# A change to a kernel

A Trainium2 kernel in Tile for eight cores. Each change is traced through the code before it is run; then its result is given, and at the end why.

## The inputs

From the reference program:

~~~python
kernel_name = 'mk_conv_attn_hybrid_d2_conv_nchw384_r4_2e5aeb'
~~~

The reference program's inputs, by name, type and shape, before any split over the cores:

~~~text
x: bfloat16 [32, 96, 32, 32]
L0_conv_qkv_w: bfloat16 [96, 288]
L0_conv_proj_w: bfloat16 [96, 96]
L0_conv_proj_b: bfloat16 [96]
L0_conv_ln_g: bfloat16 [96]
L0_conv_ln_b: bfloat16 [96]
L0_conv_fc1_w: bfloat16 [96, 384]
L0_conv_fc1_b: bfloat16 [384]
L0_conv_fc2_w: bfloat16 [384, 96]
L0_conv_fc2_b: bfloat16 [96]
L1_attn_Wk: bfloat16 [96, 96]
L1_attn_Wq: bfloat16 [96, 96]
L1_attn_Wv: bfloat16 [96, 96]
L1_attn_Wp: bfloat16 [96, 96]
L1_attn_bp: bfloat16 [96]
L1_ffn_W1: bfloat16 [384, 96]
L1_ffn_b1: bfloat16 [384]
L1_ffn_W2: bfloat16 [96, 384]
L1_ffn_b2: bfloat16 [96]
~~~

## The kernel

This version passes the check below. Parts that the changes do not touch are left out, as marked.

~~~python
import math
import concourse.bass as bass
from concourse import mybir
from concourse.masks import make_identity
AF = mybir.ActivationFunctionType
ALU = mybir.AluOpType
AX = mybir.AxisListType
BF = mybir.dt.bfloat16
F32 = mybir.dt.float32
ET = mybir.EngineType
C = 96
L = 1024
NW = 4
G8 = [list(range(8))]
# ... lines 15 to 17 left out
def blocks(nc, t, bs, val, dtype_fill=0.0):
    n = t.shape[1] // bs
    nc.gpsimd.memset(t, val)
    v = t.rearrange("p (n b) -> p n b", b=bs)
    nc.gpsimd.affine_select(out=v, in_=v, pattern=[[-bs, n], [0, bs]], compare_op=ALU.is_ge, fill=0.0, base=0, channel_multiplier=1)
    nc.gpsimd.affine_select(out=v, in_=v, pattern=[[bs, n], [0, bs]], compare_op=ALU.is_ge, fill=0.0, base=bs - 1, channel_multiplier=-1)
def bins():
    return [
        [(0, 0, 512)],
        [(0, 512, 512)],
        [(1, 128, 512)],
        [(2, 256, 512)],
        [(1, 640, 384), (3, 384, 128)],
        [(2, 768, 256), (6, 768, 256)],
        [(3, 512, 512)],
        [(4, 512, 512)],
        [(5, 640, 384), (7, 896, 128)],
    ]
def kernel(tc, ins, outs):
    nc = tc.nc
    out = outs[0]
    pid = nc.sync.partition_id()
    with (
        tc.sbuf_pool(name="cst", bufs=1) as cst,
        tc.sbuf_pool(name="wk", bufs=2) as wk,
        tc.sbuf_pool(name="w1", bufs=1) as w1,
        tc.sbuf_pool(name="sm", bufs=3) as sm,
        tc.sbuf_pool(name="pt", bufs=6) as ptp,
# ... lines 46 to 52 stand in the diff
class Kern:
    def __init__(self, tc, nc, ins, out, pid, cst, wk, w1, sm, ptp, mp, sp, opp):
        self.__dict__.update(locals())
        self.S = {}
    def mtile(self, shape, dt=F32):
        t = self.mp.tile([128, 512] if dt == F32 else [128, 1024], dt, name="mps", tag="m")
        return t
    def consts0(self):
        nc, cst, ins = self.nc, self.cst, self.ins
        self.x = []
        xv = ins["x"].rearrange("b c h w -> b c (h w)")
        for w in range(NW):
            t = cst.tile([C, L], BF, name=f"x{w}")
            self.x.append(t)
        nc.sync.dma_start(self.x[0][:], xv[bass.ds(self.pid, 1)].rearrange("b c f -> (b c) f"))
        def load(name, shape, src, eng=nc.sync):
            t = cst.tile(shape, BF, name=name)
            eng.dma_start(t[:], src)
            return t
        self.qkvw = load("qkvw", [C, 288], ins["L0_conv_qkv_w"][:, :])
        self.fc1w = load("fc1w", [C, 384], ins["L0_conv_fc1_w"][:, :], nc.gpsimd)
# ... lines 74 to 80 stand in the diff
        for w in range(1, NW):
            nc.sync.dma_start(self.x[w][:], xv[bass.ds(self.pid + 8 * w, 1)].rearrange("b c f -> (b c) f"))
        wqkv = cst.tile([C, 3, C], BF, name="wqkv")
        for i, n in enumerate(["L1_attn_Wq", "L1_attn_Wk", "L1_attn_Wv"]):
            nc.sync.dma_start(wqkv[:, i, :], ins[n][:, :])
        self.wqkv = wqkv
        self.wp = load("wp", [C, C], ins["L1_attn_Wp"][:, :])
        self.w1r = load("w1r", [76, 5, C], ins["L1_ffn_W1"][0:380, :].rearrange("(g r) c -> r g c", g=5))
        self.w2r = load("w2r", [C, 384], ins["L1_ffn_W2"][:, :])
# ... lines 90 to 96 stand in the diff
        blocks(nc, self.gnm[:], 3, 1.0 / 3)
        self.hm = cst.tile([C, C], F32, name="hm")
        blocks(nc, self.hm[:], 12, 2.0 / math.pi)
        self.onec = cst.tile([128, 1], BF, name="onec")
        nc.vector.memset(self.onec[:], 1.0)
        self.cen = cst.tile([C, C], F32, name="cen")
        nc.gpsimd.memset(self.cen[:], -1.0 / C)
        nc.gpsimd.affine_select(out=self.cen[:], in_=self.cen[:], pattern=[[-1, C]], compare_op=ALU.not_equal, fill=1.0 - 1.0 / C, base=0, channel_multiplier=1)
    def consts1(self):
# ... lines 106 to 112 stand in the diff
        p = self.mtile(None)
        nc.tensor.matmul(p[:C, 0:384], self.cen[:], fc1g[:], start=True, stop=True)
        self.fc1c = cst.tile([C, 384], BF, name="fc1c")
        V.tensor_copy(self.fc1c[:], p[:C, 0:384])
        p = self.mtile(None)
        for k in range(3):
            nc.tensor.matmul(p[:, k : k + 1], self.fc1w[:, 128 * k : 128 * k + 128], self.vecs[:, 1:2], start=True, stop=True, skip_group_check=True)
        nc.tensor.matmul(p[:C, 4:5], self.projw[:], self.vecs[:, 2:3], start=True, stop=True, skip_group_check=True)
        self.fb = cst.tile([128, 4], F32, name="fb")
        V.tensor_tensor(self.fb[:, 0:3], p[:, 0:3], self.fc1b[:], ALU.add)
        self.b0 = cst.tile([C, 1], F32, name="b0")
        V.tensor_tensor(self.b0[:], p[:C, 4:5], vf[:, 3:4], ALU.add)
        p = self.mtile(None, BF)
# ... lines 126 to 128 left out
        p = self.mtile(None, BF)
# ... lines 130 to 133 left out
        p = self.mtile(None)
        for k in range(3):
            nc.tensor.matmul(p[:, C * k : C * k + C], f2T[:, 128 * k : 128 * k + 128], self.projw[:], start=True, stop=True, skip_group_check=True)
        self.w2p = cst.tile([128, 3, C], BF, name="w2p")
        V.tensor_copy(self.w2p[:].rearrange("p a b -> p (a b)"), p[:, 0:288])
    def consts2(self):
        nc, cst = self.nc, self.cst
        V = nc.vector
        wf = cst.tile([C, 288], F32, name="wf")
        V.tensor_copy(wf[:], self.wqkv[:].rearrange("p a b -> p (a b)"))
        p = self.mtile(None)
        nc.tensor.matmul(p[:C, 0:288], self.cen[:], wf[:], start=True, stop=True)
        self.wpad = cst.tile([C, 2, 2, 6, 32], BF, name="wpad")
        nc.gpsimd.memset(self.wpad[:].rearrange("p a b c d -> p (a b c d)"), 0.0)
        for a in range(2):
            for r in range(2):
# ... lines 150 to 163 stand in the diff
            nc.gpsimd.memset(t[:].rearrange("p a b -> p (a b)"), 1.0)
            self.vp.append(t)
    def consts3(self):
        nc, cst = self.nc, self.cst
        V = nc.vector
        self.identf = cst.tile([128, 128], F32, name="identf")
        V.tensor_copy(self.identf[:], self.ident[:])
        rs = cst.tile([76, 5], F32, name="rs")
        V.tensor_reduce(rs[:], self.w1r[:], AX.X, ALU.add)
        o76 = cst.tile([76, 76], F32, name="o76")
        nc.gpsimd.memset(o76[:], -1.0 / (76 * 96))
        p = self.mtile(None)
# ... lines 176 to 179 left out
        for g in range(5):
            nc.scalar.activation(s1[:, g, :], self.w1r[:, g, :], AF.Sign, bias=nm[:, g : g + 1])
        cm = cst.tile([76, 5], F32, name="cm")
        V.tensor_reduce(cm[:], s1[:], AX.X, ALU.add)
        V.tensor_scalar(cm[:], cm[:], 1.0 / C, None, ALU.mult)
        s1c = cst.tile([76, 5, C], BF, name="s1c")
        V.tensor_tensor(s1c[:], s1[:], cm[:].unsqueeze(2).broadcast_to([76, 5, C]), ALU.subtract)
        p = self.mtile(None, BF)
        for g in range(5):
            nc.tensor.transpose(p[:C, 76 * g : 76 * g + 76], s1c[:, g, :], self.ident[:76, :76])
        V.tensor_copy(self.w1c[0:C, 0:380], p[:C, 0:380])
        yield
        rs2 = cst.tile([C, 1], F32, name="rs2")
        V.tensor_reduce(rs2[:], self.w2r[:], AX.X, ALU.add)
        b19 = cst.tile([C, C], F32, name="b19")
        nc.gpsimd.memset(b19[:, 95:96], 0.0)
        blocks(nc, b19[:, 0:95], 19, -1.0 / (19 * 384))
        p = self.mtile(None)
        nc.tensor.matmul(p[:C, 0:1], b19[:], rs2[:], start=True, stop=True)
        nm2 = cst.tile([C, 1], F32, name="nm2")
        V.tensor_copy(nm2[:], p[:C, 0:1])
        s2 = cst.tile([C, 384], BF, name="s2")
        nc.scalar.activation(s2[:], self.w2r[:], AF.Sign, bias=nm2[:])
        self.w2t = cst.tile([128, 3, C], BF, name="w2t")
        p = self.mtile(None, BF)
        for k in range(3):
            nc.tensor.transpose(p[:, C * k : C * k + C], s2[:, 128 * k : 128 * k + 128], self.ident[:C, :C])
# ... lines 207 to 214 stand in the diff
        for w in range(NW):
            t = cst.tile([97, L], BF, name=f"tn2_{w}")
            nc.gpsimd.memset(t[96:97, :], 1.0)
            self.tn2.append(t)
        gm = cst.tile([32, 32], F32, name="gm")
        nc.gpsimd.memset(gm[:, 30:32], 0.0)
        blocks(nc, gm[:, 0:30], 6, 1.0)
        gd = nc.dram_tensor("gmask_d", [32, 32], F32)
        nc.sync.dma_start(gd[:, :], gm[:])
        self.gmask = cst.tile([128, 4, 32], F32, name="gmask")
        gv = gd[:, :].rearrange("(w c) n -> c w n", c=8)
        nc.sync.dma_start(self.gmask[:], gv[bass.ds(self.pid, 1)].broadcast_to([128, 4, 32]))
        self.valid = cst.tile([128, 4], F32, name="valid")
        V.tensor_reduce(self.valid[:], self.gmask[:], AX.X, ALU.max)
        self.G = []
        for i in range(2):
            t = cst.tile([1, 32], F32, name=f"G{i}")
# ... lines 232 to 267 stand in the diff
        V = nc.vector
        x = self.x[w]
        st = sm.tile([C, 2, 6], F32, name="gst", tag="gst")
        for n in range(2):
            V.bn_stats(st[:, n, :], x[:, 512 * n : 512 * n + 512])
        mv = sm.tile([C, 2], F32, name="gmv", tag="gmv")
        V.bn_aggr(mv[:], st[:].rearrange("p a b -> p (a b)"))
        V.scalar_tensor_tensor(mv[:, 1:2], mv[:, 0:1], mv[:, 0:1], mv[:, 1:2], ALU.mult, ALU.add)
        yield
        p = self.mtile(None)
        nc.tensor.matmul(p[:C, 0:2], self.gnm[:], mv[:], start=True, stop=True)
        g = sm.tile([C, 2], F32, name="gg", tag="gg")
        V.tensor_copy(g[:], p[:C, 0:2])
        nv = sm.tile([C, 1], F32, name="gnv", tag="gnv")
        V.scalar_tensor_tensor(nv[:], g[:, 0:1], g[:, 0:1], g[:, 1:2], ALU.mult, ALU.subtract)
        V.tensor_scalar(nv[:], nv[:], -1.0, 0.0, ALU.mult, ALU.max)
        V.tensor_scalar(nv[:], nv[:], 1e-5, None, ALU.add)
        yield
        lv = sm.tile([C, 1], F32, name="glv", tag="glv")
        nc.scalar.activation(lv[:], nv[:], AF.Ln)
        r = sm.tile([C, 1], F32, name="gr", tag="gr")
        nc.scalar.activation(r[:], lv[:], AF.Exp, scale=-0.5)
        xs = self.wk.tile([C, L], BF, name="xs", tag="xs")
        V.tensor_scalar(xs[:], x[:], g[:, 0:1], r[:], ALU.subtract, ALU.mult)
        self.S["xs", w] = xs
        yield
# ... lines 294 to 316 stand in the diff
        yield
        ln = sm.tile([128, 8, 16], F32, name="nln", tag="nln")
        nc.scalar.activation(ln[:], n2[:], AF.Ln)
        qn = sm.tile([128, 8, 8], F32, name="qn", tag="qn")
        rk = sm.tile([128, 8, 8], F32, name="rk", tag="rk")
        nc.scalar.activation(rk[:], ln[:, :, 8:16], AF.Exp, scale=-0.5)
        nc.scalar.activation(qn[:], ln[:, :, 0:8], AF.Exp, scale=0.5)
        yield
        kn = self.w1.tile([128, 8, C], BF, name="kn", tag="kn")
        vq = self.w1.tile([128, 8, C], BF, name="vq", tag="vq")
        def bc(t):
            return t[:].unsqueeze(3).broadcast_to([128, 8, 8, 12])
        for t, src, r in ((kn, qkv[:, :, 96:192], rk), (vq, qkv[:, :, 192:288], qn)):
            for i in range(0, 8, 4):
                P.tensor_tensor(
                    t[:, i : i + 4, :].rearrange("p t (h d) -> p (t h) d", d=12),
                    src[:, i : i + 4, :].rearrange("p t (h d) -> p t h d", d=12),
                    r[:, i : i + 4, :].unsqueeze(3).broadcast_to([128, 4, 8, 12]),
                    ALU.mult,
                )
        yield
        p = self.mtile(None)
        for i in range(8):
            nc.tensor.matmul(p[:C, 0:C], kn[:, i, :], qkv[:, i, 192:288], start=(i == 0), stop=(i == 7))
        abd = sm.tile([C, C], BF, name="abd", tag="abd")
        V.tensor_tensor(abd[:], p[:C, 0:C], self.hm[:], ALU.mult)
        p = self.mtile(None)
        nc.tensor.matmul(p[:C, 0:C], self.wqT[:], abd[:], start=True, stop=True)
        M = sm.tile([C, C], BF, name="Mq", tag="Mq")
        V.tensor_copy(M[:], p[:C, 0:C])
        yield
        o = self.w1.tile([128, 8, C], BF, name="o0", tag="o0")
        osq = self.w1.tile([128, 8, C], BF, name="osq", tag="osq")
        on2 = sm.tile([128, 8, 8], F32, name="on2", tag="on2")
        for n in range(2):
            p = self.mtile(None)
            for i in range(4):
                j = 4 * n + i
                nc.tensor.matmul(p[:, C * i : C * i + C], xs[:, 128 * j : 128 * j + 128], M[:], start=True, stop=True, skip_group_check=True)
            sl = slice(4 * n, 4 * n + 4)
            V.tensor_tensor(o[:, sl, :], p[:, 0:384].rearrange("p (a b) -> p a b", b=C), vq[:, sl, :], ALU.add)
            P.tensor_tensor(osq[:, sl, :], o[:, sl, :], o[:, sl, :], ALU.mult)
            V.tensor_reduce(on2[:, sl, :], osq[:, sl, :].rearrange("p t (h d) -> p (t h) d", d=12), AX.X, ALU.add)
            yield
        ln2 = sm.tile([128, 8, 8], F32, name="oln", tag="oln")
        nc.scalar.activation(ln2[:], on2[:], AF.Ln)
        ro = sm.tile([128, 8, 8], F32, name="ro", tag="ro")
        nc.scalar.activation(ro[:], ln2[:], AF.Exp, scale=-0.5)
        oh = self.w1.tile([128, 8, C], BF, name="oh", tag="oh")
        yield
        for i in range(0, 8, 4):
            P.tensor_tensor(
                oh[:, i : i + 4, :].rearrange("p t (h d) -> p (t h) d", d=12),
                o[:, i : i + 4, :].rearrange("p t (h d) -> p t h d", d=12),
                ro[:, i : i + 4, :].unsqueeze(3).broadcast_to([128, 4, 8, 12]),
                ALU.mult,
            )
        yield
        p = self.mtile(None, BF)
        for i in range(8):
            nc.tensor.transpose(p[:C, 128 * i : 128 * i + 128], oh[:, i, :], self.ident[:])
# ... lines 378 to 394 stand in the diff
    def l0b(self, w):
        nc = self.nc
        V = nc.vector
        hs, oT = self.S["hs", w], self.S["oT", w]
        x1 = self.cst.tile([C, L], BF, name=f"x1_{w}")
        for n in range(2):
            sl = slice(512 * n, 512 * n + 512)
            p = self.mtile(None)
            nc.tensor.matmul(p[:C, :], self.projw[:], oT[:, sl], start=True, stop=False)
            for k in range(3):
                nc.tensor.matmul(p[:C, :], self.w2p[:, k, :], hs[:, k, sl], start=False, stop=(k == 2))
            V.scalar_tensor_tensor(x1[:, sl], p[:C, :], self.b0[:], self.x[w][:, sl], ALU.add, ALU.add)
            yield
        self.S["x1", w] = x1
    def pre(self, w):
        nc, wk = self.nc, self.wk
# ... lines 411 to 418 stand in the diff
            for i in range(4):
                j = 4 * n + i
                nc.tensor.matmul(p[:, C * i : C * i + C], tn[:, 128 * j : 128 * j + 128], self.wv[:], start=True, stop=True, skip_group_check=True)
            V.tensor_copy(vt[:, 4 * n : 4 * n + 4, :], p[:, 0:384].rearrange("p (a b) -> p a b", b=C))
            yield
        vd = nc.dram_tensor(f"vd{w}", [6144, 16], BF)
        nc.sync.dma_start(vd[:, :].rearrange("(i p j) d -> p i (j d)", p=128, j=6), vt[:])
        vp = self.vp[w % 2]
        nc.sync.dma_start(vp[:, :, 0:16], vd[:, :].rearrange("(b p) d -> p b d", p=128))
        yield
        res = []
        for a in range(2):
            dst = wk.tile([C, L], BF, name="qk%d" % a, tag="qk%d" % a)
            for n in range(2):
                p = self.mtile(None)
                first = [True] * 3
                for j in range(6):
                    for r in range(2):
                        for g in range(3):
                            h = 2 * g + r
                            lo, hi = 1024 * h + 512 * n, 1024 * h + 512 * n + 512
                            t0 = -((j - lo) // 6)
                            t1 = -((j - hi) // 6)
                            p0 = 6 * t0 + j - lo
                            cnt = t1 - t0
                            nc.tensor.matmul(
                                p[32 * g : 32 * g + 32, p0 : p0 + 6 * (cnt - 1) + 1 : 6],
                                self.wpad[:, a, r, j, :],
                                tn[:, t0:t1],
                                start=first[g],
                                stop=(j == 5 and r == 1),
                                skip_group_check=True,
                            )
                            first[g] = False
# ... lines 453 to 541 stand in the diff
        od = nc.dram_tensor(f"od{w}", [6144, 16], BF)
        nc.sync.dma_start(od[:, :].rearrange("(b p) d -> p b d", p=128), self.S["op", w][:])
        ot = wk.tile([128, 8, C], BF, name="otok", tag="otok")
        nc.sync.dma_start(ot[:], od[:, :].rearrange("(i p j) d -> p i (j d)", p=128, j=6))
        for _ in range(4):
            yield
        p = self.mtile(None, BF)
        for i in range(8):
            nc.tensor.transpose(p[:C, 128 * i : 128 * i + 128], ot[:, i, :], self.ident[:])
        oT = wk.tile([C, L], BF, name="oT1", tag="oT")
        V.tensor_copy(oT[:], p[:C, :])
        yield
        t2 = self.cst.tile([C, L], BF, name=f"t2_{w}")
        for n in range(2):
            sl = slice(512 * n, 512 * n + 512)
            p = self.mtile(None)
            nc.tensor.matmul(p[:C, :], self.wp[:], oT[:, sl], start=True, stop=True)
            V.scalar_tensor_tensor(t2[:, sl], p[:C, :], self.vf[:, 4:5], self.S["x1", w][:, sl], ALU.add, ALU.add)
            yield
        self.S["t2", w] = t2
    def exch(self, mx, parts, which, w):
        nc, sm, tc = self.nc, self.sm, self.tc
        V = nc.vector
        p = self.mtile(None)
        nc.tensor.transpose(p[0:1, 0:parts], mx[0:parts, 0:1], self.identf[0:parts, 0:parts])
        m = self.cst.tile([1, 1], F32, name=f"xm{which}{w}")
        V.tensor_reduce(m[:], p[0:1, 0:parts], AX.X, ALU.max)
        g = self.cst.tile([1, 8], F32, name=f"xg{which}{w}")
        with tc.collective(replica_groups=G8, shared_outs=[g[:]], sems=1) as cc:
            (recv,) = cc.sems
            inc = cc.remote_dma_broadcast_einops(g[:], m[:], remote_sem=recv, repeat="R p f -> S p (R f)")
            cc.wait_inc(recv, inc, acquire=[g[:]])
        self.S["g", which, w] = g
    def gamma(self, which, w):
        nc, sm = self.nc, self.sm
        V = nc.vector
        lo, hi = {0: (0, 1), 1: (0, 2), 2: (1, 2), 3: (3, 3)}[w]
        G = self.G[which]
        for v in range(lo, hi + 1):
            if ("cp", which, v) not in self.S:
                V.tensor_copy(G[:, 8 * v : 8 * v + 8], self.S["g", which, v][:])
                self.S["cp", which, v] = 1
        n = 8 * (hi - lo + 1)
        p = self.mtile(None)
        nc.tensor.matmul(p[:, 0:n], self.ones_f[:], G[:, 8 * lo : 8 * hi + 8], start=True, stop=True)
        t = sm.tile([128, 32], F32, name="gt", tag="gt")
        V.tensor_tensor(t[:, 0:n], p[:, 0:n], self.gmask[:, w, 8 * lo : 8 * hi + 8], ALU.mult)
        g = sm.tile([128, 4], F32, name="gk", tag="gk")
        V.tensor_reduce(g[:, 0:1], t[:, 0:n], AX.X, ALU.max)
        V.tensor_scalar(g[:, 1:2], g[:, 0:1], 1e-5, None, ALU.add)
        V.tensor_scalar(g[:, 0:1], g[:, 0:1], 1e-30, None, ALU.max)
        V.reciprocal(g[:, 2:4], g[:, 0:2])
        V.tensor_scalar(g[:, 2:3], g[:, 2:3], 128.0 - 1e-5, None, ALU.mult)
        V.tensor_scalar(g[:, 3:4], g[:, 3:4], 128.0, None, ALU.mult)
        k = self.cst.tile([128, 1], F32, name=f"k{which}{w}")
        V.tensor_tensor(k[:], g[:, 2:3], g[:, 3:4], ALU.min)
        V.tensor_tensor(k[:], k[:], self.valid[:, w : w + 1], ALU.mult)
        return k
    def ffa(self, w):
        nc, sm = self.nc, self.sm
# ... lines 602 to 609 stand in the diff
                p = self.mtile(None)
                nc.tensor.matmul(p[:], self.w1c[:, 128 * k : 128 * k + 128], tn2[:, 512 * n : 512 * n + 512], start=True, stop=True)
                V.tensor_reduce(mx[:, 2 * k + n : 2 * k + n + 1], p[:], AX.X, ALU.max, apply_absolute_value=True)
            yield
        V.tensor_reduce(mx[:, 6:7], mx[:, 0:6], AX.X, ALU.max)
        self.exch(mx[:, 6:7], 128, 0, w)
        yield
    def ffg(self, w):
        nc = self.nc
# ... lines 619 to 628 stand in the diff
        V = nc.vector
        h = self.S["h", w]
        y = self.cst.tile([C, L], F32, name=f"y{w}")
        mx = sm.tile([128, 8], F32, name="mx2", tag="mx")
        for n in range(2):
# ... lines 634 to 643 stand in the diff
        self.S["y", w] = y
        yield
    def ffc(self, w):
        nc, tc = self.nc, self.tc
        V = nc.vector
        k2 = self.gamma(1, w)
        yield
        fin = self.wk.tile([C, L], BF, name="fin", tag="fin")
        V.scalar_tensor_tensor(fin[:], self.S["y", w][:], k2[:C, :], self.S["t2", w][:], ALU.mult, ALU.add)
        yield
        every = self.w1.tile([C, 8, L], BF, name="every", tag="every")
        with tc.collective(replica_groups=G8, shared_outs=[every[:]], sems=1) as cc:
            (recv,) = cc.sems
            inc = cc.remote_dma_broadcast_einops(every[:], fin[:], remote_sem=recv, repeat="R p f -> S p R f")
            cc.wait_inc(recv, inc, acquire=[every[:]])
        nc.sync.dma_start(self.out[8 * w : 8 * w + 8].rearrange("b c h w -> c b (h w)"), every[:])
        yield
    def one(self, f, *a):
        f(*a)
        yield
# ... lines 664 to 709 stand in the diff
~~~

## The check

Each version is built for the chip and then run in the instruction-level simulator with its race detector on. The run must end, and the outputs must be finite and agree with the reference within bounds. A version can fail by a data race, a semaphore race, a deadlock, NaN or inf, wrong values, a read of memory that it has not written, or a refusal by the build. The simulator fills memory that was never written with NaN and refuses most reads of bytes that still belong to an earlier tile. Tile gives a tile its slot at its first write; tiles of one tag take their slots in the order in which the code first writes them, while other ready work may be reordered; a deadlock over slots is found when the kernel is built.

## Change 1, to the kernel above

~~~diff
--- before.py
+++ after.py
@@ -46,7 +46,7 @@
         tc.psum_pool(name="mp", bufs=3) as mp,
         tc.psum_pool(name="sp", bufs=2) as sp,
         tc.psum_pool(name="op", bufs=1) as opp,
-        tc.manual_schedule(engines={ET.Activation}),
+        tc.manual_schedule(engines={ET.Activation, ET.PE, ET.DVE, ET.Pool}),
     ):
         K = Kern(tc, nc, ins, out, pid, cst, wk, w1, sm, ptp, mp, sp, opp)
         K.build()
@@ -74,7 +74,7 @@
         self.fc2w = load("fc2w", [128, 3, C], ins["L0_conv_fc2_w"].rearrange("(k p) c -> p k c", p=128), nc.gpsimd)
         self.projw = load("projw", [C, C], ins["L0_conv_proj_w"][:, :], nc.gpsimd)
         vecs = cst.tile([C, 8], BF, name="vecs")
-        for i, n in enumerate(["L0_conv_ln_g", "L0_conv_ln_b", "L0_conv_fc2_b", "L0_conv_proj_b", "L1_attn_bp"]):
+        for i, n in enumerate(["L0_conv_ln_g", "L0_conv_ln_b", "L0_conv_fc2_b", "L0_conv_proj_b", "L1_attn_bp", "L1_ffn_b2"]):
             nc.gpsimd.dma_start(vecs[:, i : i + 1], ins[n].rearrange("(c o) -> c o", o=1))
         self.fc1b = load("fc1b", [128, 3], ins["L0_conv_fc1_b"].rearrange("(k p) -> p k", p=128), nc.gpsimd)
         self.vecs = vecs
@@ -90,7 +90,6 @@
         self.w1c = cst.tile([97, 384], BF, name="w1c")
         nc.vector.memset(self.w1c[:], 0.0)
         nc.sync.dma_start(self.w1c[96:97, :], ins["L1_ffn_b1"].rearrange("(o n) -> o n", o=1))
-        self.b2row = load("b2row", [1, C], ins["L1_ffn_b2"].rearrange("(o n) -> o n", o=1))
         self.ident = cst.tile([128, 128], BF, name="ident")
         make_identity(nc, self.ident[:])
         self.gnm = cst.tile([C, C], F32, name="gnm")
@@ -106,7 +105,7 @@
         nc, cst = self.nc, self.cst
         V = nc.vector
         vf = cst.tile([C, 8], F32, name="vf")
-        V.tensor_copy(vf[:, 0:5], self.vecs[:, 0:5])
+        V.tensor_copy(vf[:, 0:6], self.vecs[:, 0:6])
         self.vf = vf
         fc1g = cst.tile([C, 384], F32, name="fc1g")
         V.tensor_scalar(fc1g[:], self.fc1w[:], vf[:, 0:1], None, ALU.mult)
@@ -150,14 +149,10 @@
                 V.tensor_copy(self.wpad[:, a, r, :, 16 * r : 16 * r + 16], p[:C, 96 * a : 96 * a + 96].rearrange("p (j d) -> p j d", d=16))
         self.wv = cst.tile([C, C], BF, name="wv")
         V.tensor_copy(self.wv[:], p[:C, 192:288])
-        self.par = cst.tile([C, 2], F32, name="par")
         pm = cst.tile([C, C], F32, name="pm")
-        nc.gpsimd.memset(pm[:], 1.0)
-        v = pm[:].rearrange("p (n b) -> p n b", b=32)
-        nc.gpsimd.affine_select(out=v, in_=v, pattern=[[-32, 3], [0, 32]], compare_op=ALU.is_ge, fill=0.0, base=0, channel_multiplier=1)
-        nc.gpsimd.affine_select(out=v, in_=v, pattern=[[32, 3], [0, 32]], compare_op=ALU.is_ge, fill=0.0, base=15, channel_multiplier=-1)
-        V.tensor_reduce(self.par[:, 0:1], pm[:], AX.X, ALU.max)
-        V.tensor_scalar(self.par[:, 1:2], self.par[:, 0:1], -1.0, 1.0, ALU.mult, ALU.add)
+        blocks(nc, pm[:], 16, 1.0)
+        self.hsel = cst.tile([C, 6], F32, name="hsel")
+        V.tensor_reduce(self.hsel[:], pm[:].rearrange("p (h d) -> p h d", d=16), AX.X, ALU.max)
         self.vp = []
         for i in range(2):
             t = cst.tile([128, 48, 17], BF, name=f"vp{i}")
@@ -207,8 +202,6 @@
         V.tensor_copy(self.w2t[:].rearrange("p a b -> p (a b)"), p[:, 0:288])
         nc.vector.memset(self.w2t[:, :, 95:96], 0.0)
         yield
-        self.ones_bf = cst.tile([1, 512], BF, name="ones_bf")
-        V.memset(self.ones_bf[:], 1.0)
         self.ones_f = cst.tile([1, 128], F32, name="ones_f")
         V.memset(self.ones_f[:], 1.0)
         self.tn2 = []
@@ -232,36 +225,51 @@
             V.memset(t[:], 0.0)
             self.G.append(t)
         yield
-    def lnstats(self, src, eps, tag, sq_eng):
+    def lnstats(self, src, eps, dst, mode):
         nc, sm, wk = self.nc, self.sm, self.wk
         V = nc.vector
         sq = wk.tile([C, L], BF, name="lnsq", tag="lnsq")
-        sq_eng.tensor_tensor(sq[:], src[:], src[:], ALU.mult)
+        eng = V if mode == 0 else nc.gpsimd
+        for n in range(2):
+            sl = slice(512 * n, 512 * n + 512)
+            eng.tensor_tensor(sq[:, sl], src[:, sl], src[:, sl], ALU.mult)
+        yield
+        if mode:
+            yield
         p = self.mtile(None)
         for i in range(8):
             nc.tensor.matmul(p[:, i : i + 1], src[:, 128 * i : 128 * i + 128], self.onec[:C, :], start=True, stop=True, skip_group_check=True)
         for i in range(8):
             nc.tensor.matmul(p[:, 8 + i : 9 + i], sq[:, 128 * i : 128 * i + 128], self.onec[:C, :], start=True, stop=True, skip_group_check=True)
-        yield
         m = sm.tile([128, 16], F32, name="lnm", tag="lnm")
         V.tensor_scalar(m[:], p[:, 0:16], 1.0 / C, None, ALU.mult)
-        mm = sm.tile([128, 8], F32, name="lnmm", tag="lnmm")
-        V.tensor_tensor(mm[:], m[:, 0:8], m[:, 0:8], ALU.mult)
         var = sm.tile([128, 8], F32, name="lnv", tag="lnv")
-        V.tensor_tensor(var[:], m[:, 8:16], mm[:], ALU.subtract)
+        V.tensor_tensor(var[:], m[:, 0:8], m[:, 0:8], ALU.mult)
+        V.tensor_tensor(var[:], m[:, 8:16], var[:], ALU.subtract)
         V.tensor_scalar(var[:], var[:], 0.0, eps, ALU.max, ALU.add)
         yield
         lv = sm.tile([128, 8], F32, name="lnl", tag="lnl")
         nc.scalar.activation(lv[:], var[:], AF.Ln)
         r = sm.tile([128, 8], BF, name="lnr", tag="lnr")
         nc.scalar.activation(r[:], lv[:], AF.Exp, scale=-0.5)
+        if mode:
+            self.nd = getattr(self, "nd", 0) + 1
+            rd = nc.dram_tensor(f"rstd{self.nd}", [1, L], BF)
+            nc.sync.dma_start(rd[:, :].rearrange("o (i p) -> p (o i)", p=128), r[:])
+            bc = wk.tile([C, L], BF, name="lnbc", tag="lnbc")
+            nc.sync.dma_start(bc[:], rd[:, :].broadcast_to([C, L]))
+            for _ in range(4):
+                yield
+            V.tensor_tensor(dst[0:C, :], src[:], bc[:], ALU.mult)
+            yield
+            return
         yield
         for n in range(2):
             p = self.mtile(None)
             for i in range(4):
                 j = 4 * n + i
                 nc.tensor.matmul(p[:C, 128 * i : 128 * i + 128], r[:, j : j + 1].broadcast_to([128, C]), self.ident[:], start=True, stop=True, skip_group_check=True)
-            V.tensor_tensor(self.lnout[0:C, 512 * n : 512 * n + 512], src[:, 512 * n : 512 * n + 512], p[:C, :], ALU.mult)
+            V.tensor_tensor(dst[0:C, 512 * n : 512 * n + 512], src[:, 512 * n : 512 * n + 512], p[:C, :], ALU.mult)
             yield
     def gn(self, w):
         nc, sm = self.nc, self.sm
@@ -294,23 +302,18 @@
     def l0a(self, w):
         nc, sm, wk = self.nc, self.sm, self.wk
         V, P = nc.vector, nc.gpsimd
-        yield from self.gn(w)
         xs = self.S["xs", w]
-        qkv = wk.tile([128, 8, 288], BF, name="qkv", tag="qkv")
+        qkv = self.w1.tile([128, 8, 288], BF, name="qkv", tag="qkv")
         for i in range(8):
             p = self.mtile(None)
             nc.tensor.matmul(p[:, 0:288], xs[:, 128 * i : 128 * i + 128], self.qkvw[:], start=True, stop=True)
             V.tensor_copy(qkv[:, i, :], p[:, 0:288])
             if i % 2:
                 yield
-        xr = wk.tile([C, L], BF, name="xr", tag="xr")
-        self.lnout = xr
-        gen = self.lnstats(xs, 1e-5, "a", P)
         sq = self.w1.tile([128, 8, 192], BF, name="sqk", tag="sqk")
         for h in range(2):
             P.tensor_tensor(sq[:, 4 * h : 4 * h + 4, :], qkv[:, 4 * h : 4 * h + 4, 0:192], qkv[:, 4 * h : 4 * h + 4, 0:192], ALU.mult)
         yield
-        yield from gen
         n2 = sm.tile([128, 8, 16], F32, name="n2", tag="n2")
         for h in range(2):
             V.tensor_reduce(n2[:, 4 * h : 4 * h + 4, :], sq[:, 4 * h : 4 * h + 4, :].rearrange("p t (h d) -> p (t h) d", d=12), AX.X, ALU.add)
@@ -378,17 +381,17 @@
         oT = wk.tile([C, L], BF, name="oT", tag="oT")
         V.tensor_copy(oT[:], p[:C, :])
         self.S["oT", w] = oT
-        self.S["xr", w] = xr
         yield
     def silu(self, w):
         nc = self.nc
         hs = self.wk.tile([128, 3, L], BF, name="hs", tag="hs")
         xr = self.S["xr", w]
         for k in range(3):
-            p = self.sp.tile([128, 2, 512], F32, name="S", tag="S")
             for n in range(2):
-                nc.tensor.matmul(p[:, n, :], self.fc1c[:, 128 * k : 128 * k + 128], xr[:, 512 * n : 512 * n + 512], start=True, stop=True)
-            nc.scalar.activation(hs[:, k, :].rearrange("p (n f) -> p n f", n=2), p[:], AF.Silu, bias=self.fb[:, k : k + 1])
+                sl = slice(512 * n, 512 * n + 512)
+                p = self.mtile(None)
+                nc.tensor.matmul(p[:], self.fc1c[:, 128 * k : 128 * k + 128], xr[:, sl], start=True, stop=True)
+                nc.scalar.activation(hs[:, k, sl], p[:], AF.Silu, bias=self.fb[:, k : k + 1])
         self.S["hs", w] = hs
     def expset(self):
         self.nc.scalar.preload_act_table_set(EXPSET)
@@ -411,8 +414,7 @@
         V, P = nc.vector, nc.gpsimd
         x1 = self.S["x1", w]
         tn = wk.tile([C, L], BF, name="tn", tag="tn")
-        self.lnout = tn
-        yield from self.lnstats(x1, 1e-5, "b", P)
+        yield from self.lnstats(x1, 1e-5, tn, 0 if w == 0 else 1)
         vt = wk.tile([128, 8, C], BF, name="vt", tag="vt")
         for n in range(2):
             p = self.mtile(None)
@@ -453,89 +455,83 @@
                 V.tensor_copy(dst[:, 512 * n : 512 * n + 512], p[:C, :])
                 yield
             res.append(dst)
-        ks = []
-        for r in range(2):
-            kt = wk.tile([C, L], BF, name="km%d" % r, tag="km%d" % r)
-            V.tensor_scalar(kt[:], res[1][:], self.par[:, r : r + 1], None, ALU.mult)
-            ks.append(kt)
-        self.S["q", w], self.S["k", w], self.S["vp", w] = res[0], ks, vp
-        yield
-    def attn(self, w):
+        yield
+        km = wk.tile([C, 6, L], BF, name="km", tag="km")
+        for h in range(6):
+            V.tensor_scalar(km[:, h, :], res[1][:], self.hsel[:, h : h + 1], None, ALU.mult)
+            if h % 2:
+                yield
+        self.S["q", w], self.S["k", w], self.S["vp", w] = res[0], km, vp
+        yield
+    def bin_list(self):
+        rows = bins()
+        return [(w, pair, bi, row) for w in range(NW) for pair in ((0, 1), (2, 3), (4, 5)) for bi, row in enumerate(rows)]
+    def qk(self, job):
         nc = self.nc
-        V, P = nc.vector, nc.gpsimd
-        q, ks, vp = self.S["q", w], self.S["k", w], self.S["vp", w]
-        op = self.wk.tile([128, 48, 16], BF, name="opos", tag="opos")
-        scale = C**-0.5
-        pend = None
-        def pv(job):
-            pair, row, pt, ot, last = job
+        w, pair, bi, row = job
+        q, ks = self.S["q", w], self.S["k", w]
+        s = self.sp.tile([128, 2, 512], F32, name="S", tag="S")
+        for hh, h in enumerate(pair):
+            off = 0
+            for kb, t0, wd in row:
+                nc.tensor.matmul(
+                    s[:, hh, off : off + wd],
+                    ks[:, h, 128 * kb : 128 * kb + 128],
+                    q[:, t0 : t0 + wd],
+                    start=True,
+                    stop=True,
+                    skip_group_check=True,
+                )
+                off += wd
+        return s
+    def ex(self, job, s):
+        nc = self.nc
+        w, pair, bi, row = job
+        pt = self.ptp.tile([128, 2, 512], BF, name="pt", tag="pt")
+        nc.scalar.activation(pt[:], s[:], AF.Exp, scale=C**-0.5)
+        off = 0
+        for kb, t0, wd in row:
+            if t0 == 128 * kb:
+                d = pt[:, :, off : off + 128]
+                nc.gpsimd.affine_select(out=d, in_=d, pattern=[[0, 2], [1, 128]], compare_op=ALU.is_ge, fill=0.0, base=0, channel_multiplier=-1)
+            off += wd
+        return pt
+    def pv(self, job, pt):
+        nc = self.nc
+        V = nc.vector
+        w, pair, bi, row = job
+        vp = self.S["vp", w]
+        first = bi == 0
+        if first:
+            self.ot = self.opp.tile([128, 512], F32, name="ot", tag="ot")
+            if pair[0] == 0:
+                self.S["op", w] = self.wk.tile([128, 48, 16], BF, name="opos", tag="opos")
+        ot, op = self.ot, self.S["op", w]
+        lst = []
+        off = 0
+        for kb, t0, wd in row:
+            for c in range(wd // 128):
+                lst.append((t0 // 128 + c == kb, kb, t0 // 128 + c, off + 128 * c))
+            off += wd
+        lst.sort()
+        for dg, kb, qb, o in lst:
             for hh, h in enumerate(pair):
-                off = 0
-                lst = []
-                for kb, t0, wd in row:
-                    for c in range(wd // 128):
-                        lst.append((t0 // 128 + c == kb, kb, t0 // 128 + c, off + 128 * c))
-                    off += wd
-                lst.sort()
-                for dg, kb, qb, o in lst:
-                    s = 8 * hh + qb
-                    nc.tensor.matmul(
-                        ot[:, 17 * s : 17 * s + 17],
-                        pt[:, hh, o : o + 128],
-                        vp[:, 8 * h + kb, :],
-                        start=self.ofirst,
-                        stop=True,
-                        skip_group_check=True,
-                    )
-                    self.ofirst = False
-            if last:
-                ov = ot[:, 0:272].rearrange("p (a b) -> p a b", b=17)
-                rc = self.sm.tile([128, 16], F32, name="rc", tag="rc")
-                V.reciprocal(rc[:], ov[:, :, 16])
-                for hh, h in enumerate(pair):
-                    V.tensor_tensor(
-                        op[:, 8 * h : 8 * h + 8, :],
-                        ov[:, 8 * hh : 8 * hh + 8, 0:16],
-                        rc[:, 8 * hh : 8 * hh + 8].unsqueeze(2).broadcast_to([128, 8, 16]),
-                        ALU.mult,
-                    )
-        bl = bins()
-        for pair in ((0, 2), (4, 1), (3, 5)):
-            ot = None
-            for bi, row in enumerate(bl):
-                s = self.sp.tile([128, 2, 512], F32, name="S", tag="S")
-                off = 0
-                for kb, t0, wd in row:
-                    for hh, h in enumerate(pair):
-                        g = h // 2
-                        nc.tensor.matmul(
-                            s[:, hh, off : off + wd],
-                            ks[h % 2][32 * g : 32 * g + 32, 128 * kb : 128 * kb + 128],
-                            q[32 * g : 32 * g + 32, t0 : t0 + wd],
-                            start=True,
-                            stop=True,
-                            skip_group_check=True,
-                        )
-                    off += wd
-                pt = self.ptp.tile([128, 2, 512], BF, name="pt", tag="pt")
-                nc.scalar.activation(pt[:], s[:], AF.Exp, scale=scale)
-                off = 0
-                for kb, t0, wd in row:
-                    if t0 == 128 * kb:
-                        d = pt[:, :, off : off + 128]
-                        P.affine_select(out=d, in_=d, pattern=[[0, 2], [1, 128]], compare_op=ALU.is_ge, fill=0.0, base=0, channel_multiplier=-1)
-                    off += wd
-                if bi == 0:
-                    ot = self.opp.tile([128, 512], F32, name="ot", tag="ot")
-                if pend is not None:
-                    if pend[4] is False and pend[1] is bl[0]:
-                        self.ofirst = True
-                    pv(pend)
-                pend = (pair, row, pt, ot, bi == len(bl) - 1)
-                yield
-        pv(pend)
-        self.S["op", w] = op
-        yield
+                s = 8 * hh + qb
+                nc.tensor.matmul(
+                    ot[:, 17 * s : 17 * s + 17],
+                    pt[:, hh, o : o + 128],
+                    vp[:, 8 * h + kb, :],
+                    start=first,
+                    stop=True,
+                    skip_group_check=True,
+                )
+                first = False
+        if bi == 8:
+            ov = ot[:, 0:272].rearrange("p (a b) -> p a b", b=17)
+            rc = self.sm.tile([128, 16], F32, name="rc", tag="rc")
+            V.reciprocal(rc[:], ov[:, :, 16])
+            h = pair[0]
+            V.tensor_tensor(op[:, 8 * h : 8 * h + 16, :], ov[:, :, 0:16], rc[:].unsqueeze(2).broadcast_to([128, 16, 16]), ALU.mult)
     def post(self, w):
         nc, wk = self.nc, self.wk
         V = nc.vector
@@ -602,8 +598,7 @@
         V, P = nc.vector, nc.gpsimd
         t2 = self.S["t2", w]
         tn2 = self.tn2[w]
-        self.lnout = tn2
-        yield from self.lnstats(t2, 1e-5, "c", P)
+        yield from self.lnstats(t2, 1e-5, tn2, 0 if w == 3 else 1)
         mx = sm.tile([128, 8], F32, name="mx", tag="mx")
         for k in range(3):
             for n in range(2):
@@ -619,10 +614,11 @@
         k1 = self.gamma(0, w)
         h = self.wk.tile([128, 3, L], BF, name="hf", tag="hs")
         for k in range(3):
-            p = self.sp.tile([128, 2, 512], F32, name="S", tag="S")
             for n in range(2):
-                nc.tensor.matmul(p[:, n, :], self.w1c[:, 128 * k : 128 * k + 128], self.tn2[w][:, 512 * n : 512 * n + 512], start=True, stop=True)
-            nc.scalar.activation(h[:, k, :].rearrange("p (n f) -> p n f", n=2), p[:], AF.Gelu, scale=k1[:])
+                sl = slice(512 * n, 512 * n + 512)
+                p = self.mtile(None)
+                nc.tensor.matmul(p[:], self.w1c[:, 128 * k : 128 * k + 128], self.tn2[w][:, sl], start=True, stop=True)
+                nc.scalar.activation(h[:, k, sl], p[:], AF.Gelu, scale=k1[:])
         self.S["h", w] = h
     def ffb(self, w):
         nc, sm = self.nc, self.sm
@@ -634,10 +630,9 @@
             sl = slice(512 * n, 512 * n + 512)
             p = self.mtile(None)
             for k in range(3):
-                nc.tensor.matmul(p[:C, :], self.w2t[:, k, :], h[:, k, sl], start=(k == 0), stop=False)
-            nc.tensor.matmul(p[:C, :], self.b2row[:], self.ones_bf[:], start=False, stop=True)
-            V.tensor_reduce(mx[:C, n : n + 1], p[:C, :], AX.X, ALU.max, apply_absolute_value=True)
-            nc.scalar.copy(y[:, sl], p[:C, :])
+                nc.tensor.matmul(p[:C, :], self.w2t[:, k, :], h[:, k, sl], start=(k == 0), stop=(k == 2))
+            nc.scalar.activation(y[:, sl], p[:C, :], AF.Identity, bias=self.vf[:, 5:6])
+            V.tensor_reduce(mx[:C, n : n + 1], y[:, sl], AX.X, ALU.max, apply_absolute_value=True)
             yield
         V.tensor_reduce(mx[:C, 2:3], mx[:C, 0:2], AX.X, ALU.max)
         self.exch(mx[:, 2:3], C, 1, w)
@@ -664,46 +659,83 @@
     def seq(self, *gens):
         for g in gens:
             yield from g
-    def interleave(self, main, side, rate):
-        acc = 0.0
-        done = False
-        for _ in main:
-            acc += rate
-            while acc >= 1 and not done:
-                acc -= 1
+    def rr(self, *gens):
+        gens = [g for g in gens]
+        while gens:
+            for g in list(gens):
                 try:
-                    next(side)
+                    yield next(g)
                 except StopIteration:
-                    done = True
-        for _ in side:
-            pass
+                    gens.remove(g)
     def run(self, g):
         for _ in g:
             pass
+    def l0(self, w, *cluster):
+        def mlp():
+            xr = self.wk.tile([C, L], BF, name="xr", tag="xr")
+            self.S["xr", w] = xr
+            yield from self.lnstats(self.S["xs", w], 1e-5, xr, 0 if w == 0 else 1)
+        return self.seq(
+            self.gn(w),
+            self.rr(self.l0a(w), mlp()),
+            self.one(self.cluster, w, *cluster),
+            self.l0b(w),
+            self.one(self.consts2) if w == 0 else iter(()),
+            self.pre(w),
+        )
+    def cluster(self, w, *ffg):
+        for f in ffg:
+            self.ffg(f)
+        if w is not None:
+            self.silu(w)
+        self.expset()
     def build(self):
+        one, seq, rr = self.one, self.seq, self.rr
         self.expset()
         self.consts0()
         self.consts1()
-        self.run(self.l0a(0))
-        self.silu(0)
-        self.expset()
-        self.run(self.l0b(0))
-        self.consts2()
-        self.run(self.pre(0))
-        c3 = self.consts3()
-        one, seq = self.one, self.seq
-        def l0rest(w, *cluster):
-            return seq(self.l0a(w), *cluster, one(self.silu, w), one(self.expset), self.l0b(w), self.pre(w))
-        self.interleave(self.attn(0), seq(c3, l0rest(1)), 1.5)
-        self.interleave(self.attn(1), seq(self.post(0), self.ffa(0), l0rest(2)), 2.0)
-        self.interleave(
-            self.attn(2),
-            seq(self.post(1), self.ffa(1), self.l0a(3), one(self.silu, 3), one(self.ffg, 0), one(self.expset), self.l0b(3), self.pre(3), self.ffb(0)),
-            2.2,
-        )
-        self.interleave(
-            self.attn(3),
-            seq(self.post(2), self.ffa(2), one(self.ffg, 1), one(self.ffg, 2), one(self.expset), self.ffb(1), self.ffc(0), self.ffb(2), self.ffc(1)),
-            1.6,
-        )
+        self.run(self.l0(0))
+        jobs = self.bin_list()
+        sides = {
+            0: (lambda: rr(self.consts3(), self.l0(1)), 51),
+            1: (lambda: rr(seq(self.post(0), self.ffa(0)), self.l0(2)), 67),
+            2: (lambda: rr(seq(self.post(1), self.ffa(1)), seq(self.l0(3, 0), self.ffb(0))), 70),
+            3: (lambda: seq(self.post(2), self.ffa(2), one(self.cluster, None, 1, 2), rr(seq(self.ffb(1), self.ffc(0)), seq(self.ffb(2), self.ffc(1)))), 40),
+        }
+        s_next = self.qk(jobs[0])
+        prev = None
+        side, rate, acc = None, 0, 0.0
+        self.cnt = 0
+        def step(amount):
+            nonlocal acc, side
+            acc += amount
+            while acc >= 1:
+                acc -= 1
+                if side is not None:
+                    try:
+                        next(side)
+                        self.cnt += 1
+                    except StopIteration:
+                        side = None
+        for i, job in enumerate(jobs):
+            w = job[0]
+            if i % 27 == 0:
+                mk, n = sides[w]
+                side, rate, acc = mk(), n / 25.0, 0.0
+                self.cnt = 0
+            s = s_next
+            if i % 27 == 26 and side is not None:
+                for _ in side:
+                    self.cnt += 1
+                print("LEFT wave", w, self.cnt)
+                side = None
+            if i + 1 < len(jobs):
+                s_next = self.qk(jobs[i + 1])
+            step(rate / 2)
+            pt = self.ex(job, s)
+            step(rate / 2)
+            if prev is not None:
+                self.pv(*prev)
+            prev = (job, pt)
+        self.pv(*prev)
         self.run(seq(self.post(3), self.ffa(3), self.ffc(2), one(self.ffg, 3), self.ffb(3), self.ffc(3)))
~~~

### Trace

1. Inventory, in diff order.
   - `manual_schedule` now also fixes the order on PE, DVE and Pool.
   - `vecs` gains column 5 (`L1_ffn_b2`); `b2row` and `ones_bf` go; `vf` copies 6 columns.
   - `par` becomes `hsel` [96,6], made by `blocks(pm,16)`.
   - `lnstats` takes `dst` and `mode`; mode 1 goes through DRAM `rstd{n}` and tag `lnbc`.
   - `qkv` moves to `w1`; `xr` is made in `mlp`.
   - `silu` and `ffg` use tag `m`, 512 columns each.
   - `km` is [96,6,1024] in `wk`.
   - `attn` is split into `qk`, `ex`, `pv` over 108 jobs; pairs are (0,1), (2,3), (4,5).
   - `ffb` adds the bias through `AF.Identity` and reduces `y`.
   - `build` drives side generators by a rate.

2. Constants. `V.tensor_copy(vf[:, 0:6], self.vecs[:, 0:6])` reads columns 0..5, and the loop of six names writes exactly those. `vf[:, 5:6]` is a [96,1] fp32 bias; column 95 of `w2t` is zeroed as before. `hsel`: `blocks` with n=6, bs=16 leaves ones where p//16 == h; reduced over d this gives [96,6]. Channels are laid out as 32g+16r+d with h=2g+r, so p//16 = h. The masks agree with the head numbering.

3. Does `qk` contract correctly? `ks[:, h, 128kb:...]` and `q[:, t0:...]` both have 96 partitions from 0; the mask zeroes all but head h. Output is `s[:, hh, off:off+wd]`, at most 512 fp32, one bank per hh. Legal.

4. PSUM: `mp` 3 banks, `sp` 2 × 2 banks, `op` 1, total 8. `S` slots: `qk(jobs[i+1])` takes the slot of job i-1, whose reader `ex(i-1)` was issued earlier. At i=0, jobs 0 and 1 fill both slots; at i=1, job 2 needs slot 0, freed by `ex(0)`. `ot`: the single slot is written at bi=0 after the bi=8 readers of the previous pair. Neither order closes a cycle.

5. SBUF grows through `km`, so bytes per partition are added.
   - `wk`: nine tiles of 2048, `hs` 6144, three of 1536, `km` 12288: 41472 × 2 = 82944.
   - `w1`: 4608+3072+5×1536+16384 = 31744. `pt`: 12288.
   - `cst` persistent activations: 49152; other constants about 24300.
   - `sm`: about 3330 × 3, so about 10000.
   - Sum about 210400, against roughly 208 KiB = 212992. It fits narrowly; some constants stand on unprinted lines, so an exact total cannot be formed.

6. Fixed-order slot cycles. `hs` order is hs0, hs1, hs2, hf0, hs3, hf1, hf2, hf3: each third tile takes a slot whose last reader (`l0b` or `ffb`) was issued before. For `oT`, `post(0)` and `l0a(2)` run side by side; their predecessors were consumed by `l0b(0)` and `l0b(1)`. Every `mtile` is read before the next yield, as `lnstats` no longer yields between its sums and `V.tensor_scalar(m[:], p[:, 0:16], ...)`. No cycle is found in the printed lines.

7. `lnstats` mode 1: `r` goes to `rd`, then is broadcast to `bc`. The write view `"o (i p) -> p (o i)"` covers all 1024 elements, so `bc` is complete. Tile orders the read of `rd` after the write, since both are accesses it tracks. The four yields only place the consumer later.

8. First turn of `build`: job 0 needs `S["q",0]`, which `self.run(self.l0(0))` makes. At i=26 the side is drained before `qk(jobs[27])`, so q, km and vp of w=1 exist.

9. Where is the last `pv` of a wave? Each iteration ends with `self.pv(*prev)` and then `prev = (job, pt)`. At i=0 there is none; at i=1 `pv(job 0)`; at i=13 `pv(job 12)`; at i=26 `pv(job 25)`. Job 26 is w=0, pair (4,5), bi=8, and its `pv` is issued at the end of i=27. It alone holds `V.tensor_tensor(op[:, 8 * h : 8 * h + 16, :], ...)` with h=4, the write of `op[:, 32:48, :]`.

10. Does the side of wave 1 start before that? At i=27, `i % 27 == 0` makes `rr(seq(self.post(0), self.ffa(0)), self.l0(2))` with rate 67/25 = 2.68. After `qk(jobs[28])`, `step(1.34)` gives acc 1.34 and one `next(side)`. `rr` advances its first generator, so `post(0)` runs to its first yield. That stretch contains
    `nc.sync.dma_start(od[:, :].rearrange("(b p) d -> p b d", p=128), self.S["op", w][:])`
    and the load of `ot`; the yields (`for _ in range(4)`) come after. `pv(job 26)` is still to be issued.

11. Could dependency tracking rescue it? Tile derives RAW and WAR from the order in which accesses are traced. At the DMA, the traced writes of `opos` are those of pairs (0,1) and (2,3), heads 0..3, `op[:, 0:32, :]`. The later write to 32:48 becomes a WAR: it waits for the DMA to finish. The DMA therefore reads 16 × 16 bf16 = 512 bytes per partition that nothing has written. The removed `attn` ended with `pv(pend)` before storing `S["op", w]`, which had closed this.

12. Is the slot fresh? `opos` in `wk` has two slots; w=0 is the first tile of the tag, so rows 32:48 are unwritten memory. Waves 1 to 3 repeat the pattern: at i=81 the rate is 1.6, the two steps reach 1.6 before `pv`, and `post(2)` starts one job early. Only `post(3)` follows the final `self.pv(*self...)` call, `self.pv(*prev)`.

13. Remaining: `vp[0]` is rewritten by `pre(2)`, many side steps after i=27, so `pv(job 26)` is issued first. `ffb` reads `y` on DVE after ScalarE writes it, tracked by Tile.

14. Weighing: the early read of `opos` is fixed by the Python order and occurs on every schedule. It should be met as a read of never-written bytes. The narrow SBUF sum is a lesser risk. The forecast is a failure by reading unwritten memory.

Verdict before the run: it reads memory that it has not written, or goes out of bounds (chance of passing: 4 in 100).

### Result

The version read memory that it had not written, or went out of bounds.

~~~text
concourse.bass_interp.WorkerFailure: Worker process crashed during simulation: 1 (exit code 1), 2 (exit code 1), 3 (exit code 1), 4 (exit code 1), 5 (exit code 1), 6 (exit code 1), 7 (exit code 1), 8 (exit code 1)
Worker 1 raised RuntimeError: Attempt to read data for sbuf tensor opos_723 (id: 101) accessed memory that's partially uninitialized
(The other workers' errors are in this exception's `raised`, and on stderr.)
~~~

## Trying a fix

Steps 9 to 12 found this. `opos_723` is the `opos` tile whose rows 32:48 `pv` of job 26 writes only after `post(0)` has traced its DMA. The repair issues that `pv` before any wave's side is made, covering i=27, 54 and 81 together.

~~~diff
--- before.py
+++ after.py
@@ -721,4 +721,7 @@
             w = job[0]
             if i % 27 == 0:
+                if prev is not None:
+                    self.pv(*prev)
+                    prev = None
                 mk, n = sides[w]
                 side, rate, acc = mk(), n / 25.0, 0.0
~~~

At i=27, 54 and 81 the third write of `opos` is traced before `post` can start, so its DMA waits for all 48 rows. `prev = None` keeps `pv` from being issued twice. It waits only on `ex` of the previous job, already issued, so no slot cycle arises, and no tile is added. The failing run reached simulation, so the build had passed. A wrong value or race that the first fault hid remains the main risk. Chance of passing: 83 in 100.

The patched version passed the check.

The run confirms that the early read is gone; the patched version was not run on a chip. The patch cures the fault by tying the late `pv` to the wave boundary: it is now issued ahead of `qk(jobs[i + 1])` and the side's first steps, not after them. The forecast's "It waits only on `ex` of the previous job" is too narrow: that `pv` also needs its `vp` load and `ot`. No printed place repeats the slip; `post(3)` already follows the final `pv`.

## Why change 1 failed

The rule, which comes from the code and from the check's ban on unwritten reads: Tile takes dependencies from the order in which accesses are traced, so a write traced after a read can only wait for that read. A producer that runs one job late must be issued before the next phase's side may read its tile. A chip would be harmed: heads 4 and 5 of waves 0 to 2 would be stored from old SBUF bytes (not run).

The trace in hindsight. Steps 9 to 11 decided it. Recounts agree: 1.34, one advance of `post(0)` at the first step, rows 32:48, 512 bytes. Step 12 has one misquote, "`self.pv(*self...)`"; the code says `self.pv(*prev)`, which the same sentence goes on to give. The runs settle two doubts: the space of step 5 (210428 bytes of about 208 KiB by its terms, resting partly on unprinted constants) and the slot cycles of step 6, since the build of the patched version finished too.

To carry over. When a loop is software-pipelined so that its last consumer or writer slips into the next phase, list what that phase's first advances read (for a late writer) or overwrite (for a late consumer), and run the schedule counter by hand up to the late write.
